# A change to a kernel

A Trainium2 kernel in raw Bass. Each change is traced through the code before it is run; then its result is given, and at the end why.

## The inputs

From the reference program:

~~~python
kernel_name = 'mk_macaron_d1_jaxref_r8_e4ce5d'
~~~

The reference program's inputs, by name, type and shape:

~~~text
L0_attn_x: float32 [2, 512, 256]
L0_attn_ln1_g: float32 [256]
L0_attn_ln1_b: float32 [256]
L0_attn_ln2_g: float32 [256]
L0_attn_ln2_b: float32 [256]
L0_attn_tm_decay: float32 [256]
L0_attn_tm_first: float32 [256]
L0_attn_tm_mk: float32 [1, 1, 256]
L0_attn_tm_mv: float32 [1, 1, 256]
L0_attn_tm_mr: float32 [1, 1, 256]
L0_attn_Wk: float32 [256, 256]
L0_attn_Wv: float32 [256, 256]
L0_attn_Wr: float32 [256, 256]
L0_attn_Wo: float32 [256, 256]
L0_attn_cm_mk: float32 [1, 1, 256]
L0_attn_cm_mr: float32 [1, 1, 256]
L0_attn_Wkey: float32 [1024, 256]
L0_attn_Wval: float32 [256, 1024]
L0_attn_Wcr: float32 [256, 256]
L0_ffn_router_w: float32 [8, 256]
L0_ffn_shared_gate: float32 [176, 256]
L0_ffn_shared_up: float32 [176, 256]
L0_ffn_shared_down: float32 [256, 176]
L0_ffn_w_gate: float32 [8, 176, 256]
L0_ffn_w_up: float32 [8, 176, 256]
L0_ffn_w_down: float32 [8, 256, 176]
~~~

## The kernel

This version passes the check below. Parts that the changes do not touch are left out, as marked.

~~~python
from contextlib import ExitStack
import concourse.bass as bass
import numpy as np
from concourse import mybir
B, S, H = 2, 512, 256
E, I, TOPK = 8, 176, 2
FF = 4 * H
P = 128
T = S // P
KH = H // P
EC = E * I // P
RUN = P // E
SC = 3
TAIL = I - P
HALF = P // 2
ROUTER_AT = TAIL
QUAD = 32
QUAD_AT = ROUTER_AT // QUAD * QUAD
MC = FF // P
SLOTS = 4
LN_OF_PASS = [0, 1, 6, 7]
LN_OF_MIX = [2, 4]
LN_OF_CHAN = [3, 5]
BLOCK_OF_LN = [0, 1, 0, 0, 1, 1, 0, 1]
EPS = 1e-5
NO_HISTORY = -1e38
TINY = 1.1754944e-38
G1, B1, G2, B2, FIRST, MIX_R, MIX_K, MIX_V, CMIX_K, CMIX_R = range(10)
NVEC = 10
def ring_steps():
    def experts(j, lo, hi):
        return [("expert", j, c) for c in range(lo, hi)]
    def shared(j, s):
        return [("shared", j, s)]
    def mix(w, b):
        return [(w, b, 0)]
    def key(b, lo, hi):
        return [("key", b, i) for i in range(lo, hi)]
# ... lines 39 to 46 left out
RING = ring_steps()
STEP = {step: n for n, step in enumerate(RING)}
ACT_READS = {"shared": 1, "expert": 1, "r": 2, "k": 0, "v": 0, "key": 2}
DVE_READS = {"shared": 1, "expert": 1, "r": 0, "k": 2, "v": 2, "key": 2}
def act_reads(n):
    return sum(ACT_READS[kind] + (kind == "shared" and i == 0) for kind, _, i in RING[:n + 1])
def dve_reads(n):
    return sum(DVE_READS[kind] for kind, _, _ in RING[:n + 1])
def macaron_kernel(nc, x_d, expert_gu_d, expert_down_d, shared_gu_d, shared_down_d,
                   rkv_d, wo_d, cr_d, key_d, val_d, vec_d, ident_d, tie_d, out_d):
    f32, f32r, bf16 = mybir.dt.float32, mybir.dt.float32r, mybir.dt.bfloat16
    ALU, ACT, AX = mybir.AluOpType, mybir.ActivationFunctionType, mybir.AxisListType
    ctx = ExitStack()
    with ctx:
        def sb(name, shape, dt=f32):
            return ctx.enter_context(nc.sbuf_tensor(name, shape, dt))
        def sem(name):
            return ctx.enter_context(nc.semaphore(name))
# ... lines 65 to 84 left out
        minus_half = sb("minus_half", [P, T])
        X = sb("X", [P, B, T, H])
        X1 = sb("X1", [P, B, T, H])
        X2 = sb("X2", [P, B, T, H])
        normed = sb("normed", [P, B, T, H])
        stats = sb("stats", [P, 8, T, 6])
        mv = sb("mv", [P, 8, T, 2])
        var_eps = sb("var_eps", [P, 8, 2, T])
        rstd = sb("rstd", [P, 8, 2, T])
        offset = sb("offset", [P, B, T])
        actT_hi = sb("actT_hi", [P, B, KH, S], f32r)
        actT_lo = sb("actT_lo", [P, B, KH, S], f32r)
        actT_bf = sb("actT_bf", [P, B, KH, S], bf16)
        hT = sb("hT", [P, KH, S + 1])
        delta = sb("delta", [P, KH, S])
        mixed = sb("mixed", [P, 3, KH, S])
        row_max = sb("row_max", [P, B, T])
# ... lines 102 to 137 left out
        bank = [ctx.enter_context(nc.psum_tensor(f"bank{n}", [P, S], f32)) for n in range(8)]
        OUT, TR = 4, 6
        def ring_bank(n, side):
            return bank[2 * side + n % 2]
        def tok(n, t):
            return bank[n + t // 2][:, (t % 2) * H:(t % 2 + 1) * H]
        def pair_of(buf, q):
            return buf[:, 2 * q:2 * q + 2, :].rearrange("p t h -> p (t h)")
# ... lines 146 to 152 left out
        GROUPS = [(0, 2), (2, 5), (5, 8), (8, 11)]
# ... lines 154 to 167 left out
        normed_ready = sem("normed_ready")
        actT_lo_ready = sem("actT_lo_ready")
        offset_ready = sem("offset_ready")
        max_ready = sem("max_ready")
        shift_ready = sem("shift_ready")
        soft_step = sem("soft_step")
        comb_ready = sem("comb_ready")
        dve_read_ring = sem("dve_read_ring")
        own_residual_ready = sem("own_residual_ready")
        inner_ready = sem("inner_ready")
        shared_inner_lo_ready = sem("shared_inner_lo_ready")
        ffn_done = sem("ffn_done")
        delta_ready = sem("delta_ready")
        mixed_ready = sem("mixed_ready")
        kv_in_lo_ready = sem("kv_in_lo_ready")
        key_in_ready = sem("key_in_ready")
        cr_in_ready = sem("cr_in_ready")
        key_in_lo_ready = sem("key_in_lo_ready")
        rwkv_ready = sem("rwkv_ready")
        silu_lo_ready = sem("silu_lo_ready")
        x2_ready = sem("x2_ready")
        y_ready = sem("y_ready")
        n2_ready = sem("n2_ready")
        shared_hi_ready = sem("shared_hi_ready")
        actT_bf_ready = sem("actT_bf_ready")
        actT_copied = sem("actT_copied")
        hT_copied = sem("hT_copied")
        exp_ready = sem("exp_ready")
        comb_all_ready = sem("comb_all_ready")
        act_read_ring = sem("act_read_ring")
# ... lines 198 to 204 left out
        key_w_hi_ready = sem("key_w_hi_ready")
        val_hi_ready = sem("val_hi_ready")
        silu_hi_ready = sem("silu_hi_ready")
        half_ready = sem("half_ready")
        rstd_ready = sem("rstd_ready")
        inner_rstd_ready = sem("inner_rstd_ready")
        halved = sem("halved")
        half_residual_ready = sem("half_residual_ready")
        key_w_lo_ready = sem("key_w_lo_ready")
        gain_ready = sem("gain_ready")
        shared_down_lo_ready = sem("shared_down_lo_ready")
        val_lo_ready = sem("val_lo_ready")
        kv_w_lo_ready = sem("kv_w_lo_ready")
        x12_ready = sem("x12_ready")
# ... lines 219 to 229 left out
        def x_half(b, h):
            return x_d[b].rearrange("(t p) h -> p t h", p=P)[:, 2 * h:2 * h + 2, :]
        @block.sync
        def _(sp):
            for h in range(2):
                sp.dma_start(X[:, 0, 2 * h:2 * h + 2, :], x_half(0, h)).then_inc(x0_loaded[h], 16)
            sp.dma_start(shared_gu, shared_gu_d).then_inc(shared_loaded, 16)
            sp.dma_start(X[:, 1, :, :], x_d[1].rearrange("(t p) h -> p t h", p=P)).then_inc(x1_loaded, 16)
            sp.dma_start(shared_down, shared_down_d).then_inc(shared_down_loaded, 16)
            sp.wait_ge(gu_loaded[1], 16)
            sp.dma_start(key_stage, key_d).then_inc(key_loaded, 16)
            sp.wait_ge(down_loaded, 16)
            sp.wait_ge(key_w_lo_ready, 4)
            sp.dma_start(val_stage, val_d).then_inc(val_loaded, 16)
            sp.dma_start(kv_stage, rkv_d[:, 1:3].rearrange("p w k m -> p (w k m)")).then_inc(kv_loaded, 16)
            sp.dma_start(r_w[:, :, :], rkv_d[:, 0]).then_inc(r_loaded, 16)
            sp.dma_start(wo_w[:, :, :], wo_d).then_inc(wo_loaded, 16)
            sp.dma_start(cr_w[:, :, :], cr_d).then_inc(cr_loaded, 16)
            for b in range(B):
                for q in range(2):
                    sp.wait_ge(ffn_done, 2 * (2 + b) + q + 1)
                    sp.dma_start(out_d[b].rearrange("(t p) h -> p t h", p=P)[:, 2 * q:2 * q + 2, :],
                                 X1[:, b, 2 * q:2 * q + 2, :]).then_inc(stored, 16)
            sp.wait_ge(stored, 16 * 2 * B)
        @block.gpsimd
        def _(pool):
            g = nc.gpsimd
            def inv_std(q, halves=range(2)):
                for h in halves:
                    tiles = slice(2 * h, 2 * h + 2)
                    pool.wait_ge(var_ready, 2 * q + h + 1)
                    g.tensor_tensor(rstd[:, q, 0, tiles], var_eps[:, q, 0, tiles], minus_half[:, tiles],
                                    ALU.pow).then_inc(rstd_ready, 1)
                if q in LN_OF_MIX:
                    g.tensor_tensor(rstd[:, q, 1, :], var_eps[:, q, 1, :], minus_half[:, :],
                                    ALU.pow).then_inc(inner_rstd_ready, 1)
            def half_residual(j):
                b = j % 2
                for h in range(2):
                    pool.wait_ge(normed_ready, T * LN_OF_PASS[j] + 2 * h + 2)
                    g.tensor_tensor(pair_of(X1[:, b], h), pair_of(normed[:, b], h),
                                    minus_half[:, 0:1].broadcast_to([P, 2 * H]), ALU.mult).then_inc(halved, 1)
                    pool.wait_ge(halved, 2 * (j - 1) + h + 1)
                    g.tensor_tensor(pair_of(X[:, b], h), pair_of(X[:, b], h), pair_of(X1[:, b], h),
                                    ALU.subtract).then_inc(half_residual_ready, 1)
            def split_key_weights():
                kh, kl = (w[:, :, :].rearrange("p k m -> p (k m)") for w in (key_hi, key_lo))
                for n in range(4):
                    cols = slice(n * S, (n + 1) * S)
                    pool.wait_ge(key_w_hi_ready, n + 1)
                    g.tensor_tensor(kl[:, cols], key_stage[:, cols], kh[:, cols].bitcast(f32),
                                    ALU.subtract).then_inc(key_w_lo_ready, 1)
            def split_value_weights():
                pool.wait_ge(val_hi_ready, 1)
                vh, vl = (w[:, :, :].rearrange("p m h -> p (m h)") for w in (val_hi, val_lo))
                for n in range(4):
                    cols = slice(n * S, (n + 1) * S)
                    g.tensor_tensor(vl[:, cols], val_stage[:, cols], vh[:, cols].bitcast(f32),
                                    ALU.subtract).then_inc(val_lo_ready, 1)
            def split_kv_weights():
                for w in range(2):
                    pool.wait_ge(kv_w_hi_ready, w + 1)
                    g.tensor_tensor(kv_lo[:, w].rearrange("p k m -> p (k m)"), kv_stage[:, w * KH * H:(w + 1) * KH * H],
                                    kv_hi[:, w].rearrange("p k m -> p (k m)").bitcast(f32),
                                    ALU.subtract).then_inc(kv_w_lo_ready, 1)
            def split_shared(j, s):
                if s == 0 and j == 1:
                    pool.wait_ge(val_lo_ready, 4)
                if s == 0 and j == 2:
                    pool.wait_ge(rstd_ready, 2 * LN_OF_PASS[3] + 1)
                pool.wait_ge(shared_inner_hi_ready, 2 * j + s + 1)
                rows = slice(HALF, P) if s == 0 else slice(0, P)
                hi = (shared_main_hi if s else shared_tail)[j % 2][rows, :]
                lo = (shared_main_lo if s else shared_tail)[j % 2][rows, :]
                g.tensor_tensor(lo, sig_f[rows, s, :], hi.bitcast(f32), ALU.subtract).then_inc(shared_inner_lo_ready, 1)
                if s == 0:
                    pool.wait_ge(shared_inner_lo_ready, 2 * j + 1)
            def r_over_b(b):
                for k in range(KH):
                    pool.wait_ge(e2_ready, 4 * b + 2 * k + 2)
                    g.tensor_tensor(e2_inv[:, k, :], e2_inv[:, k, :], sig_r[:, k, :], ALU.mult).then_inc(gain_ready, 1)
            def add_x1(b):
                pool.wait_ge(normed_ready, T * (LN_OF_CHAN[b] + 1))
                g.tensor_tensor(X2[:, b], X1[:, b], X2[:, b], ALU.add).then_inc(x12_ready, 1)
            def add_channel_mix(b):
                for q in range(2):
                    pool.wait_ge(y_ready, 2 * b + q + 1)
                    pool.wait_ge(x12_ready, b + 1)
                    g.tensor_tensor(pair_of(X[:, b], q), pair_of(sig_cr, q), pair_of(X2[:, b], q),
                                    ALU.add).then_inc(chan_done, 1)
            g.memset(minus_half[:, :], -0.5).then_inc(half_ready, 1)
            def load_gate_up(n):
                lo, hi = GROUPS[n]
                g.dma_start(expert_gu[:, lo:hi].rearrange("p c g k m -> p (c g k m)"),
                            expert_gu_d[:, lo:hi].rearrange("p c g k m -> p (c g k m)")).then_inc(gu_loaded[n], 16)
# ... lines 325 to 331 left out
            inv_std(1)
            pool.wait_ge(shared_down_hi_ready, 1)
            g.tensor_tensor(shared_down_lo[:].rearrange("p s h -> p (s h)"), shared_down,
                            shared_down_hi[:].rearrange("p s h -> p (s h)").bitcast(f32),
                            ALU.subtract).then_inc(shared_down_lo_ready, 1)
            split_key_weights()
            split_value_weights()
            for s in range(2):
                split_shared(1, s)
            inv_std(2)
            split_kv_weights()
            half_residual(1)
            r_over_b(0)
            inv_std(3)
            inv_std(4)
            add_x1(0)
            r_over_b(1)
            inv_std(5)
            add_channel_mix(0)
            inv_std(6)
            add_x1(1)
            add_channel_mix(1)
            inv_std(7, [0])
            split_shared(2, 0)
            split_shared(2, 1)
            inv_std(7, [1])
            half_residual(2)
        @block.scalar
        def _(act):
            a = nc.scalar.activation
            def filled(n, side):
                act.wait_ge(ring_filled, 2 * n + side + 1)
            def copy_actT(j):
                for k in range(KH):
                    act.wait_ge(transposed, KH * LN_OF_PASS[j] + k + 1)
                    a(actT_bf[:, j % 2, k, :], bank[TR + k][:, :], ACT.Copy).then_inc(actT_bf_ready, 1)
                for k in range(KH):
                    a(actT_hi[:, j % 2, k, :], bank[TR + k][:, :], ACT.Copy).then_inc(actT_copied, 1)
            def copy_hi(j, k):
                act.wait_ge(transposed, KH * LN_OF_PASS[j] + k + 1)
                a(actT_hi[:, j % 2, k, :], bank[TR + k][:, :], ACT.Copy).then_inc(actT_copied, 1)
            def copy_bf(j, k):
                act.wait_ge(actT_lo_ready, KH * j + k + 1)
                a(actT_bf[:, j % 2, k, :], bank[TR + k][:, :], ACT.Copy).then_inc(actT_bf_ready, 1)
            def copy_hT(i, gain, offset, chunks=range(KH)):
                for k in chunks:
                    act.wait_ge(transposed, KH * (i + 2) + k + 1)
                    if i in (1, 3):
                        act.wait_ge(mixed_ready, 3 * (i + 1))
                    if i == 2:
                        act.wait_ge(cr_in_ready, KH)
                    a(hT[:, k, 1:S + 1], bank[TR + k][:, :], ACT.Identity, bias=vec[:, offset, k:k + 1],
                      scale=vec[:, gain, k:k + 1]).then_inc(hT_copied, 1)
            def keep_inner_norm(q):
                b = BLOCK_OF_LN[q]
                act.wait_ge(offset_ready, b + 1)
                for t in range(T):
                    a(X2[:, b, t, :], X1[:, b, t, :], ACT.Identity, bias=offset[:, b, t:t + 1],
                      scale=rstd[:, q, 1, t:t + 1]).then_inc(n2_ready, 1)
            def exp_logits(j):
                act.wait_ge(shift_ready, j + 1)
                a(sig_neg[:, j % 2], shifted[:, j % 2], ACT.Sigmoid, scale=-1.0)
                a(weight[:, j % 2], shifted[:, j % 2], ACT.Sigmoid).then_inc(exp_ready, 1)
            def copy_comb(j):
                act.wait_ge(comb_spread, j + 1)
                if j >= 2:
                    act.wait_ge(inner_ready, (j - 1) * EC)
                a(comb_all[:, j % 2, :], bank[TR + 1][:, :].bitcast(bf16)[:, 0:S], ACT.Copy).then_inc(comb_all_ready, 1)
            def sigmoid_used(n):
                if n >= 2:
                    act.wait_ge(dve_read_ring, dve_reads(n - 2))
            def expert(j, c):
                n = STEP["expert", j, c]
                filled(n, 0)
                sigmoid_used(n)
                a(sig_bf[:, n % 2, :], ring_bank(n, 0)[:, :], ACT.Sigmoid).then_inc(act_read_ring, 1)
            def shared(j, s):
                n = STEP["shared", j, s]
                filled(n, 0)
                if j:
                    act.wait_ge(shared_inner_lo_ready, 2 * j - 1 + s)
                if s == 0:
                    a(logitsT[QUAD_AT:QUAD_AT + QUAD, :], ring_bank(n, 1)[QUAD_AT:QUAD_AT + QUAD, :],
                      ACT.Copy).then_inc(act_read_ring, 1)
                    a(sig_f[HALF:P, s, :], ring_bank(n, 1)[0:HALF, :], ACT.Sigmoid).then_inc(act_read_ring, 1)
                else:
                    a(sig_f[:, s, :], ring_bank(n, 0)[:, :], ACT.Sigmoid).then_inc(act_read_ring, 1)
            def round_shared(j, s):
                n = STEP["shared", j, s]
                act.wait_ge(dve_read_ring, dve_reads(n))
                if s == 0:
                    a(shared_tail[j % 2][HALF:P, :], sig_f[HALF:P, s, :], ACT.Copy)
                    a(shared_tail[j % 2][0:HALF, :], sig_f[HALF:P, s, :], ACT.Copy).then_inc(shared_inner_hi_ready, 1)
                else:
                    a(shared_main_hi[j % 2], sig_f[:, s, :], ACT.Copy).then_inc(shared_inner_hi_ready, 1)
            def r_sigmoid(b):
                n = STEP["r", b, 0]
                if b:
                    act.wait_ge(gain_ready, KH * b)
                for k in range(KH):
                    filled(n, k)
                    a(sig_r[:, k, :], ring_bank(n, k)[:, :], ACT.Sigmoid).then_inc(act_read_ring, 1)
            def load_exp_table(b):
                a(table_probe[:, b:b + 1], vec[:, G1, 0:1], ACT.Exp)
            def k_exp(b):
                n = STEP["k", b, 0]
                if b == 0:
                    act.wait_ge(shared_inner_lo_ready, 4)
                for k in range(KH):
                    act.wait_ge(dve_read_ring, dve_reads(n) - KH + k + 1)
                    a(e2[:, k, :], ww_rel[:, k, :], ACT.Exp).then_inc(e2_ready, 1)
                    a(e2_inv[:, k, :], ww_rel[:, k, :], ACT.Exp, scale=-1.0).then_inc(e2_ready, 1)
            def cr_sigmoid(b):
                for q in range(2):
                    act.wait_ge(cr_made, 2 * b + q + 1)
                    if b:
                        act.wait_ge(chan_done, 2 * b)
                    a(pair_of(sig_cr, q), bank[TR + q][:, :], ACT.Sigmoid).then_inc(sig_cr_ready, 1)
            def round_kv_in(b, w):
                if b:
                    act.wait_ge(val_step, 1)
                for k in range(KH):
                    act.wait_ge(mixed_ready, 6 * b + KH * (w + 1) + k + 1)
                    a(kv_in_hi[b][w][:, k, :], mixed[:, w + 1, k, :], ACT.Copy).then_inc(kv_in_hi_ready, 1)
            def round_key_in(b):
                for k in range(KH):
                    act.wait_ge(key_in_ready, KH * b + k + 1)
                    a(actT_hi[:, b, k, :], key_in[:, k, :], ACT.Copy).then_inc(key_in_hi_ready, 1)
            def key(b, i):
                n = STEP["key", b, i]
                if (b, i) > (0, 0):
                    act.wait_ge(silu_lo_ready, b * MC + 2 * i)
                for side in range(2):
                    m = 2 * i + side
                    filled(n, side)
                    a(sig_key[:, m % 2, :], ring_bank(n, side)[:, :], ACT.Sigmoid).then_inc(act_read_ring, 1)
                for side in range(2):
                    m = 2 * i + side
                    act.wait_ge(dve_read_ring, dve_reads(n) - 1 + side)
                    a(silu_hi[:, m % SLOTS, :], sig_key[:, side, :], ACT.Copy).then_inc(silu_hi_ready, 1)
            def round_key_weights(n):
                act.wait_ge(key_loaded, 16)
                cols = slice(n * S, (n + 1) * S)
                a(key_hi[:].rearrange("p k m -> p (k m)")[:, cols], key_stage[:, cols], ACT.Copy).then_inc(key_w_hi_ready, 1)
# ... lines 476 to 482 left out
            def experts(j, lo, hi):
                for c in range(lo, hi):
                    expert(j, c)
# ... lines 486 to 494 left out
            expert(0, 4)
            for n in range(1, 4):
                round_key_weights(n)
            shared(0, 1)
            expert(0, 5)
            copy_comb(0)
            expert(0, 6)
            copy_hi(1, 0)
            expert(0, 7)
            copy_hi(1, 1)
            expert(0, 8)
            round_shared(0, 1)
            copy_bf(1, 0)
            expert(0, 9)
            copy_bf(1, 1)
            shared(1, 0)
            expert(0, 10)
            round_shared(1, 0)
            exp_logits(1)
            shared(1, 1)
            round_shared(1, 1)
            act.wait_ge(val_loaded, 16)
            a(val_hi[:].rearrange("p m h -> p (m h)"), val_stage, ACT.Copy).then_inc(val_hi_ready, 1)
            act.wait_ge(kv_loaded, 16)
            for w in range(2):
                a(kv_hi[:, w].rearrange("p k m -> p (k m)"), kv_stage[:, w * KH * H:(w + 1) * KH * H],
                  ACT.Copy).then_inc(kv_w_hi_ready, 1)
            copy_comb(1)
            experts(1, 0, 3)
            copy_hT(0, G1, B1, [0])
            expert(1, 3)
            copy_hT(0, G1, B1, [1])
            experts(1, 4, 7)
            round_kv_in(0, 0)
            r_sigmoid(0)
            expert(1, 7)
            round_kv_in(0, 1)
            keep_inner_norm(2)
            load_exp_table(0)
            k_exp(0)
            experts(1, 8, EC)
            copy_hT(1, G2, B2)
            round_key_in(0)
            cr_sigmoid(0)
            key(0, 0)
            key(0, 1)
            copy_hT(2, G1, B1)
            round_kv_in(1, 0)
# ... lines 543 to 547 left out
            key(0, 2)
            key(0, 3)
            copy_hT(3, G2, B2)
            round_key_in(1)
            key(1, 0)
            cr_sigmoid(1)
            key(1, 1)
            key(1, 2)
            copy_actT(2)
            key(1, 3)
            shared(2, 0)
            round_shared(2, 0)
            exp_logits(2)
            shared(2, 1)
            experts(2, 0, 2)
            round_shared(2, 1)
            expert(2, 2)
            copy_comb(2)
            experts(2, 3, 6)
            copy_hi(3, 0)
            expert(2, 6)
            copy_hi(3, 1)
            expert(2, 7)
            copy_bf(3, 0)
            expert(2, 8)
            copy_bf(3, 1)
            expert(2, 9)
            shared(3, 0)
            expert(2, 10)
            round_shared(3, 0)
            exp_logits(3)
            shared(3, 1)
            round_shared(3, 1)
            copy_comb(3)
            experts(3, 0, EC)
        @block.vector
        def _(dve):
            v = nc.vector
            def filled(n, side):
                dve.wait_ge(ring_filled, 2 * n + side + 1)
            PARTS = 9
            def take_stats(q, src, tiles=range(T)):
                b = BLOCK_OF_LN[q]
                for t in tiles:
                    v.bn_stats(stats[:, q, t, :], src[:, b, t, :]).then_inc(bn_done, 1)
                for t in tiles:
                    dve.wait_ge(bn_done, T * q + t + 1)
                    v.bn_aggr(mv[:, q, t, :], stats[:, q, t, :]).then_inc(aggr_done, 1)
            def finish_half(q, h):
                tiles = slice(2 * h, 2 * h + 2)
                dve.wait_ge(aggr_done, T * q + 2 * h + 2)
                var = mv[:, q, tiles, 1]
                if q in LN_OF_MIX:
                    v.tensor_scalar(var_eps[:, q, 1, tiles], var, EPS, None, ALU.add)
                    v.tensor_scalar(var_eps[:, q, 0, tiles], var, 1.0 + EPS, EPS * EPS,
                                    ALU.mult, ALU.add).then_inc(var_ready, 1)
                else:
                    v.tensor_scalar(var_eps[:, q, 0, tiles], var, EPS, None, ALU.add).then_inc(var_ready, 1)
            def norm_half(q, src, h):
                b = BLOCK_OF_LN[q]
                dve.wait_ge(rstd_ready, 2 * q + h + 1)
                for t in (2 * h, 2 * h + 1):
                    v.tensor_scalar(normed[:, b, t, :], src[:, b, t, :], mv[:, q, t, 0:1], rstd[:, q, 0, t:t + 1],
                                    ALU.subtract, ALU.mult).then_inc(normed_ready, 1)
            def norm(q, src):
                for h in range(2):
                    norm_half(q, src, h)
            def inner_offset(q):
                dve.wait_ge(inner_rstd_ready, LN_OF_MIX.index(q) + 1)
                v.scalar_tensor_tensor(offset[:, BLOCK_OF_LN[q], :], mv[:, q, :, 0], -1.0, rstd[:, q, 1, :],
                                       ALU.mult, ALU.mult).then_inc(offset_ready, 1)
            def split_actT(j, chunks=range(KH)):
                for k in chunks:
                    dve.wait_ge(actT_copied, KH * j + k + 1)
                    v.tensor_tensor(actT_lo[:, j % 2, k, :], bank[TR + k][:, :],
                                    actT_hi[:, j % 2, k, :].bitcast(f32), ALU.subtract).then_inc(actT_lo_ready, 1)
            def shift_logits(j):
                b = j % 2
                dve.wait_ge(logits_made, j + 1)
                at = ROUTER_AT - QUAD_AT
                logits = bank[TR][:, 0:T * QUAD].rearrange("p (t q) -> p t q", q=QUAD)[:, :, at:at + E]
                v.tensor_reduce(row_max[:, b, :], logits, AX.X, ALU.max).then_inc(max_ready, 1)
                dve.wait_ge(max_ready, j + 1)
                v.tensor_tensor(shifted[:, b], logits, row_max[:, b, :].unsqueeze(2).broadcast_to([P, T, E]),
                                ALU.subtract).then_inc(shift_ready, 1)
            def combine_weights(j, lo, hi):
                b = j % 2
                w = weight[:, b]
                for part in range(lo, hi):
                    if part == 0:
                        dve.wait_ge(exp_ready, j + 1)
                        v.reciprocal(sig_neg[:, b], sig_neg[:, b]).then_inc(soft_step, 1)
                        continue
                    dve.wait_ge(soft_step, (PARTS - 1) * j + part)
                    if part == 1:
                        v.tensor_tensor(w, w, sig_neg[:, b], ALU.mult).then_inc(soft_step, 1)
                    if part == 2:
                        v.tensor_reduce(row_sum[:, b, :], w, AX.X, ALU.add).then_inc(soft_step, 1)
                    if part == 3:
                        v.reciprocal(row_inv[:, b, :], row_sum[:, b, :]).then_inc(soft_step, 1)
                    if part == 4:
                        v.tensor_tensor(w, w, row_inv[:, b, :].unsqueeze(2).broadcast_to([P, T, E]),
                                        ALU.mult).then_inc(soft_step, 1)
                    if part == 5:
                        v.tensor_tensor(pair[:, :, :, :], w.unsqueeze(2).broadcast_to([P, T, E, E]),
                                        w.unsqueeze(3).broadcast_to([P, T, E, E]), ALU.subtract).then_inc(soft_step, 1)
                    if part == 6:
                        v.tensor_tensor(beats[:, :, :, :], pair[:, :, :, :],
                                        tie[:, :, :].unsqueeze(1).broadcast_to([P, T, E, E]),
                                        ALU.is_ge).then_inc(soft_step, 1)
                    if part == 7:
                        v.tensor_reduce(rank[:, :, :], beats[:, :, :, :], AX.X, ALU.add).then_inc(soft_step, 1)
                    if part == 8:
                        if j:
                            dve.wait_ge(comb_spread, j)
                        v.scalar_tensor_tensor(comb[:, :, :, :],
                                               rank[:, :, :].unsqueeze(3).broadcast_to([P, T, E, RUN]), float(TOPK),
                                               w.unsqueeze(3).broadcast_to([P, T, E, RUN]),
                                               ALU.is_lt, ALU.mult).then_inc(comb_ready, 1)
            def expert(j, c):
                n = STEP["expert", j, c]
                dve.wait_ge(act_read_ring, act_reads(n))
                filled(n, 1)
                v.tensor_tensor(inner[:, c, :], sig_bf[:, n % 2, :], ring_bank(n, 1)[:, :],
                                ALU.mult).then_inc(dve_read_ring, 1)
            def shared(j, s):
                n = STEP["shared", j, s]
                dve.wait_ge(act_read_ring, act_reads(n))
                filled(n, 1)
                rows = slice(HALF, P) if s == 0 else slice(0, P)
                v.tensor_tensor(sig_f[rows, s, :], sig_f[rows, s, :], ring_bank(n, 1)[rows, :],
                                ALU.mult).then_inc(dve_read_ring, 1)
            def split_shared(j, s):
                dve.wait_ge(shared_inner_hi_ready, 2 * j + s + 1)
                rows = slice(HALF, P) if s == 0 else slice(0, P)
                hi = (shared_main_hi if s else shared_tail)[j % 2][rows, :]
                lo = (shared_main_lo if s else shared_tail)[j % 2][rows, :]
                v.tensor_tensor(lo, sig_f[rows, s, :], hi.bitcast(f32), ALU.subtract).then_inc(shared_inner_lo_ready, 1)
            def times_comb(j, lo, hi):
                dve.wait_ge(comb_all_ready, j + 1)
                dve.wait_ge(dve_read_ring, dve_reads(STEP["expert", j, hi - 1]))
                v.tensor_tensor(inner[:, lo:hi, :], inner[:, lo:hi, :],
                                comb_all[:, j % 2, :].unsqueeze(1).broadcast_to([P, hi - lo, S]),
                                ALU.mult).then_inc(inner_ready, hi - lo)
            def half_residual(j, q):
                b = j % 2
                dve.wait_ge(normed_ready, T * LN_OF_PASS[j] + 2 * q + 2)
                v.scalar_tensor_tensor(pair_of(X[:, b], q), pair_of(normed[:, b], q), 0.5, pair_of(X[:, b], q),
                                       ALU.mult, ALU.add).then_inc(own_residual_ready, 1)
            def finish_ffn(j, q):
                b = j % 2
                dve.wait_ge(down_made, 2 * j + q + 1)
                if j in (0, 3):
                    dve.wait_ge(own_residual_ready, (j == 3) * 2 + q + 1)
                else:
                    dve.wait_ge(half_residual_ready, 2 * (j - 1) + q + 1)
                v.scalar_tensor_tensor(pair_of(X1[:, b], q), bank[OUT + q][:, :], 0.5,
                                       pair_of(X[:, b], q), ALU.mult, ALU.add).then_inc(ffn_done, 1)
                if j < 2:
                    dve.wait_ge(ffn_done, 2 * j + q + 1)
                    take_stats(LN_OF_MIX[j], X1, (2 * q, 2 * q + 1))
                    finish_half(LN_OF_MIX[j], q)
            deltas = [0]
            def take_delta(chunks=range(KH)):
                for k in chunks:
                    deltas[0] += 1
                    dve.wait_ge(hT_copied, deltas[0])
                    v.tensor_tensor(delta[:, k, :], hT[:, k, 1:S + 1], hT[:, k, 0:S], ALU.subtract).then_inc(delta_ready, 1)
            def mix_into(dst, m, k):
                return v.scalar_tensor_tensor(dst, delta[:, k, :], vec[:, m, k:k + 1], hT[:, k, 0:S], ALU.mult, ALU.add)
# ... lines 718 to 725 left out
            def split_kv_in(b, w):
                for k in range(KH):
                    dve.wait_ge(kv_in_hi_ready, (2 * b + w) * KH + k + 1)
                    v.tensor_tensor(kv_in_lo[b][w][:, k, :], mixed[:, w + 1, k, :],
                                    kv_in_hi[b][w][:, k, :].bitcast(f32), ALU.subtract).then_inc(kv_in_lo_ready, 1)
# ... lines 731 to 741 left out
            def wkv_part(b):
                n = STEP["v", b, 0]
                for k in range(KH):
                    filled(n, k)
                    dve.wait_ge(e2_ready, 4 * b + 2 * k + 1)
                    v.tensor_tensor(e2[:, k, :], e2[:, k, :], ring_bank(n, k)[:, :], ALU.mult).then_inc(dve_read_ring, 1)
            def rwkv_part(b, chunks=range(KH)):
                n = STEP["v", b, 0]
                for k in chunks:
                    dve.wait_ge(dve_read_ring, dve_reads(n) - KH + k + 1)
                    dve.wait_ge(gain_ready, KH * b + k + 1)
                    v.tensor_tensor(rwkv[:, k, :], e2[:, k, :], e2_inv[:, k, :], ALU.mult).then_inc(rwkv_ready, 1)
# ... lines 754 to 761 left out
            def mix_key(b):
                for k in range(KH):
                    dve.wait_ge(delta_ready, KH * (2 * b + 1) + k + 1)
                    mix_into(key_in[:, k, :], CMIX_K, k).then_inc(key_in_ready, 1)
            def mix_cr(b):
                if b:
                    dve.wait_ge(cr_made, 2 * b)
                for k in range(KH):
                    dve.wait_ge(delta_ready, KH * (2 * b + 1) + k + 1)
                    mix_into(cr_in[:, k, :], CMIX_R, k).then_inc(cr_in_ready, 1)
            def split_key_in(b):
                for k in range(KH):
                    dve.wait_ge(key_in_hi_ready, KH * b + k + 1)
                    v.tensor_tensor(actT_lo[:, b, k, :], key_in[:, k, :], actT_hi[:, b, k, :].bitcast(f32),
                                    ALU.subtract).then_inc(key_in_lo_ready, 1)
# ... lines 777 to 790 left out
            def split_silu(b, i):
                for side in range(2):
                    m = 2 * i + side
                    dve.wait_ge(silu_hi_ready, b * MC + m + 1)
                    v.tensor_tensor(silu_lo[:, m % SLOTS, :], sig_key[:, side, :],
                                    silu_hi[:, m % SLOTS, :].bitcast(f32), ALU.subtract).then_inc(silu_lo_ready, 1)
            def gate_value(b, q):
                dve.wait_ge(val_made, 2 * b + q + 1)
                dve.wait_ge(sig_cr_ready, 2 * b + q + 1)
                s = pair_of(sig_cr, q)
                v.tensor_tensor(s, s, bank[OUT + q][:, :], ALU.mult).then_inc(y_ready, 1)
            def finish_chan(b, q):
                dve.wait_ge(chan_done, 2 * b + q + 1)
                take_stats(LN_OF_PASS[2 + b], X, (2 * q, 2 * q + 1))
                finish_half(LN_OF_PASS[2 + b], q)
            def experts(j, lo, hi):
                for c in range(lo, hi):
                    expert(j, c)
# ... lines 809 to 817 left out
            v.tensor_tensor(shared_gu_lo[:].rearrange("p s k m -> p (s k m)"), shared_gu,
                            shared_gu_hi[:].rearrange("p s k m -> p (s k m)").bitcast(f32),
                            ALU.subtract).then_inc(shared_lo_ready, 1)
            split_actT(0)
            experts(0, 0, 2)
            dve.wait_ge(x1_loaded, 16)
            take_stats(1, X)
            for h in range(2):
                finish_half(1, h)
            shared(0, 0)
            expert(0, 2)
            shift_logits(0)
            half_residual(0, 0)
            expert(0, 3)
            combine_weights(0, 0, 4)
            expert(0, 4)
            dve.wait_ge(ident_loaded, 16)
            v.tensor_copy(ident_bf[:, :], ident[:, :]).then_inc(consts_ready, 1)
            combine_weights(0, 4, 6)
            dve.wait_ge(tie_loaded, 16)
            combine_weights(0, 6, PARTS)
            dve.wait_ge(vec_loaded, 16)
            v.tensor_scalar(first_rel[:, :], vec[:, FIRST, :], -NO_HISTORY, None, ALU.add).then_inc(consts_ready, 1)
            shared(0, 1)
            expert(0, 5)
# ... lines 843 to 852 left out
            expert(0, 10)
            shift_logits(1)
            times_comb(0, 4, 8)
            shared(1, 1)
            times_comb(0, 8, EC)
            combine_weights(1, 0, PARTS)
            half_residual(0, 1)
            finish_ffn(0, 0)
            finish_ffn(0, 1)
            expert(1, 0)
            norm_half(2, X1, 0)
            expert(1, 1)
            norm_half(2, X1, 1)
# ... lines 866 to 955 left out
            times_comb(2, 6, EC)
            shared(3, 1)
            combine_weights(3, 0, PARTS)
            split_shared(3, 0)
            split_shared(3, 1)
            finish_ffn(2, 0)
            half_residual(3, 0)
            half_residual(3, 1)
            finish_ffn(2, 1)
            experts(3, 0, 4)
            times_comb(3, 0, 3)
            experts(3, 4, 7)
            times_comb(3, 3, 6)
            experts(3, 7, 10)
# ... lines 970 to 975 left out
        def _(pe):
# ... lines 977 to 995 left out
            def transpose_ln(q):
# ... lines 997 to 1001 left out
                    pe.wait_ge(x2_ready, q - 1)
                if q in (4, 6):
                    pe.wait_ge(sig_cr_ready, q - 2)
                for k in range(KH):
                    for t in range(T):
                        if k == 0:
                            pe.wait_ge(normed_ready, T * q + t + 1)
                        last = nc.tensor.transpose(bank[TR + k][:, t * P:(t + 1) * P],
                                                   normed[:, b, t, k * P:(k + 1) * P], ident[:, :])
                    last.then_inc(transposed, 1)
            def transpose_logits(j):
                rows = slice(QUAD_AT, QUAD_AT + QUAD)
                pe.wait_ge(act_read_ring, act_reads(STEP["shared", j, 0]) - 1)
# ... lines 1015 to 1027 left out
            def split_product(out, w_hi, w_lo, x_hi, x_lo):
                for k in range(KH):
                    for i, (w, x) in enumerate(((w_hi, x_hi), (w_hi, x_lo), (w_lo, x_hi))):
                        last = mm(out, w(k), x(k), start=(k == 0 and i == 0), stop=(k == KH - 1 and i == 2))
                return last
            def expert(j, c):
                n = STEP["expert", j, c]
                if j == 0 and c in [lo for lo, _ in GROUPS]:
                    pe.wait_ge(gu_loaded[[lo for lo, _ in GROUPS].index(c)], 16)
                pe.wait_ge(actT_bf_ready, KH * (j + 1))
                for side in range(2):
                    ring_free(n, side)
                    for k in range(KH):
                        last = mm(ring_bank(n, side)[:, :], expert_gu[:, c, side, k, :], actT_bf[:, j % 2, k, :],
                                  start=(k == 0), stop=(k == KH - 1))
                    last.then_inc(ring_filled, 1)
            def shared(j, s):
                n = STEP["shared", j, s]
                pe.wait_ge(actT_lo_ready, KH * (j + 1))
                for side in range(2) if s else [1]:
                    ring_free(n, side)
                    chunk = 1 + side if s else 0
                    split_product(ring_bank(n, side)[:, :],
                                  lambda k: shared_gu_hi[:, chunk, k, :], lambda k: shared_gu_lo[:, chunk, k, :],
                                  lambda k: actT_hi[:, j % 2, k, :], lambda k: actT_lo[:, j % 2, k, :],
                                  ).then_inc(ring_filled, 1 if s else 2)
            def down(j, q):
                for t in (2 * q, 2 * q + 1):
                    down_tile(j, t)
# ... lines 1057 to 1123 left out
            def key(b, i):
                n = STEP["key", b, i]
                if b == 0 and i == 0:
                    pe.wait_ge(key_w_lo_ready, 4)
                pe.wait_ge(key_in_lo_ready, KH * (b + 1))
                for side in range(2):
                    ring_free(n, side)
                    ms = slice((2 * i + side) * P, (2 * i + side + 1) * P)
                    split_product(ring_bank(n, side)[:, :], lambda k: key_hi[:, k, ms], lambda k: key_lo[:, k, ms],
                                  lambda k: actT_hi[:, b, k, :], lambda k: actT_lo[:, b, k, :]).then_inc(ring_filled, 1)
# ... lines 1134 to 1153 left out
            def experts(j, lo, hi):
                for c in range(lo, hi):
                    expert(j, c)
# ... lines 1157 to 1238 left out
def _channels_first(w):
    w = np.ascontiguousarray(w.T)
    return np.ascontiguousarray(w.reshape(w.shape[0] // P, P, w.shape[1]).transpose(1, 0, 2))
def kernel(**inputs):
# ... lines 1243 to 1278 left out
    args = [nc.dram_tensor(n, v.shape, mybir.dt.from_np(v.dtype), kind="ExternalInput").ap() for n, v in arrays.items()]
    args.append(nc.dram_tensor("result", (B, S, H), mybir.dt.float32, kind="ExternalOutput").ap())
# ... lines 1281 to 1284 left out
~~~

## The check

Each version is built for the chip and then run in the instruction-level simulator with its race detector on. The run must end, and the outputs must be finite and agree with the reference within bounds. A version can fail by a data race, a semaphore race, a deadlock, NaN or inf, wrong values, a read of memory that it has not written, or a refusal by the build. The simulator fills memory that was never written with NaN and refuses most reads of bytes that still belong to an earlier tile. The race detector takes semaphore waits and drains, with what follows from them, as order. Queue order serves between TensorE's matmuls and transposes, except in the row-tile case below; on another engine it does not order a compute instruction's write after an earlier compute instruction's read, whatever the distance. It also counts as data races, when nothing orders them, two engines on one PSUM bank and 32-partition quadrant, reads included; two matmuls from different row tiles of one tiling mode into one bank and quadrant; and two Pool instructions in which different Q7 cores both read or both write the same 16 partitions, the cores being counted from each operand's start partition. A wait on an engine's compute instruction covers its earlier compute instructions. Most reads of SBUF or PSUM bytes last written under another tensor's name are refused, padding included.

## Change 1, to the kernel above

~~~diff
--- before.py
+++ after.py
@@ -24,6 +24,7 @@
 BLOCK_OF_LN = [0, 1, 0, 0, 1, 1, 0, 1]
 EPS = 1e-5
 NO_HISTORY = -1e38
+ACT_NORMS = {1: (1, 3), 2: (1, 3), 6: (1, 3), 7: (1, 3)}
 TINY = 1.1754944e-38
 G1, B1, G2, B2, FIRST, MIX_R, MIX_K, MIX_V, CMIX_K, CMIX_R = range(10)
 NVEC = 10
@@ -52,6 +53,12 @@
     return sum(ACT_READS[kind] + (kind == "shared" and i == 0) for kind, _, i in RING[:n + 1])
 def dve_reads(n):
     return sum(DVE_READS[kind] for kind, _, _ in RING[:n + 1])
+def act_normed(q, t):
+    return sum(n < q or u <= t for n, tiles in ACT_NORMS.items() if n <= q for u in tiles)
+def dve_normed(q, t):
+    return T * q + t + 1 - act_normed(q, t)
+def offsets_made(q, h):
+    return sum(2 for n in range(q) if n in ACT_NORMS or n in LN_OF_PASS) + h + 1
 def macaron_kernel(nc, x_d, expert_gu_d, expert_down_d, shared_gu_d, shared_down_d,
                    rkv_d, wo_d, cr_d, key_d, val_d, vec_d, ident_d, tie_d, out_d):
     f32, f32r, bf16 = mybir.dt.float32, mybir.dt.float32r, mybir.dt.bfloat16
@@ -92,6 +99,9 @@
         var_eps = sb("var_eps", [P, 8, 2, T])
         rstd = sb("rstd", [P, 8, 2, T])
         offset = sb("offset", [P, B, T])
+        neg_mean_rstd = sb("neg_mean_rstd", [P, 8, T])
+        residual_scale = sb("residual_scale", [P, 4, T])
+        residual_offset = sb("residual_offset", [P, 4, T])
         actT_hi = sb("actT_hi", [P, B, KH, S], f32r)
         actT_lo = sb("actT_lo", [P, B, KH, S], f32r)
         actT_bf = sb("actT_bf", [P, B, KH, S], bf16)
@@ -173,7 +183,6 @@
         soft_step = sem("soft_step")
         comb_ready = sem("comb_ready")
         dve_read_ring = sem("dve_read_ring")
-        own_residual_ready = sem("own_residual_ready")
         inner_ready = sem("inner_ready")
         shared_inner_lo_ready = sem("shared_inner_lo_ready")
         ffn_done = sem("ffn_done")
@@ -188,6 +197,8 @@
         x2_ready = sem("x2_ready")
         y_ready = sem("y_ready")
         n2_ready = sem("n2_ready")
+        act_normed_ready = sem("act_normed_ready")
+        half_residual_ready = sem("half_residual_ready")
         shared_hi_ready = sem("shared_hi_ready")
         actT_bf_ready = sem("actT_bf_ready")
         actT_copied = sem("actT_copied")
@@ -208,8 +219,8 @@
         half_ready = sem("half_ready")
         rstd_ready = sem("rstd_ready")
         inner_rstd_ready = sem("inner_rstd_ready")
-        halved = sem("halved")
-        half_residual_ready = sem("half_residual_ready")
+        offset_made = sem("offset_made")
+        residual_scale_ready = sem("residual_scale_ready")
         key_w_lo_ready = sem("key_w_lo_ready")
         gain_ready = sem("gain_ready")
         shared_down_lo_ready = sem("shared_down_lo_ready")
@@ -260,18 +271,23 @@
                     pool.wait_ge(var_ready, 2 * q + h + 1)
                     g.tensor_tensor(rstd[:, q, 0, tiles], var_eps[:, q, 0, tiles], minus_half[:, tiles],
                                     ALU.pow).then_inc(rstd_ready, 1)
+                    residual_scalars(q, h)
                 if q in LN_OF_MIX:
                     g.tensor_tensor(rstd[:, q, 1, :], var_eps[:, q, 1, :], minus_half[:, :],
                                     ALU.pow).then_inc(inner_rstd_ready, 1)
-            def half_residual(j):
-                b = j % 2
-                for h in range(2):
-                    pool.wait_ge(normed_ready, T * LN_OF_PASS[j] + 2 * h + 2)
-                    g.tensor_tensor(pair_of(X1[:, b], h), pair_of(normed[:, b], h),
-                                    minus_half[:, 0:1].broadcast_to([P, 2 * H]), ALU.mult).then_inc(halved, 1)
-                    pool.wait_ge(halved, 2 * (j - 1) + h + 1)
-                    g.tensor_tensor(pair_of(X[:, b], h), pair_of(X[:, b], h), pair_of(X1[:, b], h),
-                                    ALU.subtract).then_inc(half_residual_ready, 1)
+            def residual_scalars(q, h):
+                tiles = slice(2 * h, 2 * h + 2)
+                if q in ACT_NORMS or q in LN_OF_PASS:
+                    pool.wait_ge(rstd_ready, 2 * q + h + 1)
+                    g.scalar_tensor_tensor(neg_mean_rstd[:, q, tiles], mv[:, q, tiles, 0], -1.0, rstd[:, q, 0, tiles],
+                                           ALU.mult, ALU.mult).then_inc(offset_made, 1)
+                if q in LN_OF_PASS:
+                    j = LN_OF_PASS.index(q)
+                    g.tensor_scalar(residual_scale[:, j, tiles], rstd[:, q, 0, tiles], 0.5, 1.0,
+                                    ALU.mult, ALU.add).then_inc(residual_scale_ready, 1)
+                    pool.wait_ge(offset_made, offsets_made(q, h))
+                    g.tensor_scalar(residual_offset[:, j, tiles], neg_mean_rstd[:, q, tiles], 0.5, None,
+                                    ALU.mult).then_inc(residual_scale_ready, 1)
             def split_key_weights():
                 kh, kl = (w[:, :, :].rearrange("p k m -> p (k m)") for w in (key_hi, key_lo))
                 for n in range(4):
@@ -309,7 +325,7 @@
                     pool.wait_ge(e2_ready, 4 * b + 2 * k + 2)
                     g.tensor_tensor(e2_inv[:, k, :], e2_inv[:, k, :], sig_r[:, k, :], ALU.mult).then_inc(gain_ready, 1)
             def add_x1(b):
-                pool.wait_ge(normed_ready, T * (LN_OF_CHAN[b] + 1))
+                pool.wait_ge(normed_ready, dve_normed(LN_OF_CHAN[b], T - 1))
                 g.tensor_tensor(X2[:, b], X1[:, b], X2[:, b], ALU.add).then_inc(x12_ready, 1)
             def add_channel_mix(b):
                 for q in range(2):
@@ -340,7 +356,6 @@
                 split_shared(1, s)
             inv_std(2)
             split_kv_weights()
-            half_residual(1)
             r_over_b(0)
             inv_std(3)
             inv_std(4)
@@ -355,7 +370,6 @@
             split_shared(2, 0)
             split_shared(2, 1)
             inv_std(7, [1])
-            half_residual(2)
         @block.scalar
         def _(act):
             a = nc.scalar.activation
@@ -388,6 +402,21 @@
                 for t in range(T):
                     a(X2[:, b, t, :], X1[:, b, t, :], ACT.Identity, bias=offset[:, b, t:t + 1],
                       scale=rstd[:, q, 1, t:t + 1]).then_inc(n2_ready, 1)
+            def norm_tile(q, src, t):
+                b = BLOCK_OF_LN[q]
+                act.wait_ge(offset_made, offsets_made(q, t // 2))
+                a(normed[:, b, t, :], src[:, b, t, :], ACT.Identity, bias=neg_mean_rstd[:, q, t:t + 1],
+                  scale=rstd[:, q, 0, t:t + 1]).then_inc(act_normed_ready, 1)
+            def half_residual(j, tiles=range(T)):
+                b = j % 2
+                for t in tiles:
+                    q = LN_OF_PASS[j]
+                    act.wait_ge(normed_ready, dve_normed(q, t))
+                    if q in ACT_NORMS:
+                        act.wait_ge(act_normed_ready, act_normed(q, t))
+                    act.wait_ge(residual_scale_ready, 4 * j + 2 * (t // 2) + 2)
+                    a(X[:, b, t, :], X[:, b, t, :], ACT.Identity, bias=residual_offset[:, j, t:t + 1],
+                      scale=residual_scale[:, j, t:t + 1]).then_inc(half_residual_ready, 1)
             def exp_logits(j):
                 act.wait_ge(shift_ready, j + 1)
                 a(sig_neg[:, j % 2], shifted[:, j % 2], ACT.Sigmoid, scale=-1.0)
@@ -498,6 +527,8 @@
             shared(0, 1)
             expert(0, 5)
             copy_comb(0)
+            norm_tile(1, X, 1)
+            norm_tile(1, X, 3)
             expert(0, 6)
             copy_hi(1, 0)
             expert(0, 7)
@@ -505,8 +536,10 @@
             expert(0, 8)
             round_shared(0, 1)
             copy_bf(1, 0)
+            half_residual(0, (0, 1))
             expert(0, 9)
             copy_bf(1, 1)
+            half_residual(0, (2, 3))
             shared(1, 0)
             expert(0, 10)
             round_shared(1, 0)
@@ -520,7 +553,11 @@
                 a(kv_hi[:, w].rearrange("p k m -> p (k m)"), kv_stage[:, w * KH * H:(w + 1) * KH * H],
                   ACT.Copy).then_inc(kv_w_hi_ready, 1)
             copy_comb(1)
-            experts(1, 0, 3)
+            expert(1, 0)
+            norm_tile(2, X1, 1)
+            expert(1, 1)
+            norm_tile(2, X1, 3)
+            expert(1, 2)
             copy_hT(0, G1, B1, [0])
             expert(1, 3)
             copy_hT(0, G1, B1, [1])
@@ -533,6 +570,7 @@
             load_exp_table(0)
             k_exp(0)
             experts(1, 8, EC)
+            half_residual(1)
             copy_hT(1, G2, B2)
             round_key_in(0)
             cr_sigmoid(0)
@@ -551,6 +589,8 @@
             round_key_in(1)
             key(1, 0)
             cr_sigmoid(1)
+            norm_tile(6, X, 1)
+            norm_tile(6, X, 3)
             key(1, 1)
             key(1, 2)
             copy_actT(2)
@@ -562,8 +602,11 @@
             experts(2, 0, 2)
             round_shared(2, 1)
             expert(2, 2)
+            norm_tile(7, X, 1)
             copy_comb(2)
-            experts(2, 3, 6)
+            expert(2, 3)
+            norm_tile(7, X, 3)
+            experts(2, 4, 6)
             copy_hi(3, 0)
             expert(2, 6)
             copy_hi(3, 1)
@@ -571,6 +614,7 @@
             copy_bf(3, 0)
             expert(2, 8)
             copy_bf(3, 1)
+            half_residual(2)
             expert(2, 9)
             shared(3, 0)
             expert(2, 10)
@@ -579,7 +623,10 @@
             shared(3, 1)
             round_shared(3, 1)
             copy_comb(3)
-            experts(3, 0, EC)
+            for c in range(T):
+                expert(3, c)
+                half_residual(3, [c])
+            experts(3, T, EC)
         @block.vector
         def _(dve):
             v = nc.vector
@@ -607,6 +654,8 @@
                 b = BLOCK_OF_LN[q]
                 dve.wait_ge(rstd_ready, 2 * q + h + 1)
                 for t in (2 * h, 2 * h + 1):
+                    if t in ACT_NORMS.get(q, ()):
+                        continue
                     v.tensor_scalar(normed[:, b, t, :], src[:, b, t, :], mv[:, q, t, 0:1], rstd[:, q, 0, t:t + 1],
                                     ALU.subtract, ALU.mult).then_inc(normed_ready, 1)
             def norm(q, src):
@@ -689,18 +738,10 @@
                 v.tensor_tensor(inner[:, lo:hi, :], inner[:, lo:hi, :],
                                 comb_all[:, j % 2, :].unsqueeze(1).broadcast_to([P, hi - lo, S]),
                                 ALU.mult).then_inc(inner_ready, hi - lo)
-            def half_residual(j, q):
-                b = j % 2
-                dve.wait_ge(normed_ready, T * LN_OF_PASS[j] + 2 * q + 2)
-                v.scalar_tensor_tensor(pair_of(X[:, b], q), pair_of(normed[:, b], q), 0.5, pair_of(X[:, b], q),
-                                       ALU.mult, ALU.add).then_inc(own_residual_ready, 1)
             def finish_ffn(j, q):
                 b = j % 2
                 dve.wait_ge(down_made, 2 * j + q + 1)
-                if j in (0, 3):
-                    dve.wait_ge(own_residual_ready, (j == 3) * 2 + q + 1)
-                else:
-                    dve.wait_ge(half_residual_ready, 2 * (j - 1) + q + 1)
+                dve.wait_ge(half_residual_ready, T * j + 2 * q + 2)
                 v.scalar_tensor_tensor(pair_of(X1[:, b], q), bank[OUT + q][:, :], 0.5,
                                        pair_of(X[:, b], q), ALU.mult, ALU.add).then_inc(ffn_done, 1)
                 if j < 2:
@@ -827,7 +868,6 @@
             shared(0, 0)
             expert(0, 2)
             shift_logits(0)
-            half_residual(0, 0)
             expert(0, 3)
             combine_weights(0, 0, 4)
             expert(0, 4)
@@ -856,7 +896,6 @@
             shared(1, 1)
             times_comb(0, 8, EC)
             combine_weights(1, 0, PARTS)
-            half_residual(0, 1)
             finish_ffn(0, 0)
             finish_ffn(0, 1)
             expert(1, 0)
@@ -959,8 +998,6 @@
             split_shared(3, 0)
             split_shared(3, 1)
             finish_ffn(2, 0)
-            half_residual(3, 0)
-            half_residual(3, 1)
             finish_ffn(2, 1)
             experts(3, 0, 4)
             times_comb(3, 0, 3)
@@ -1005,7 +1042,9 @@
                 for k in range(KH):
                     for t in range(T):
                         if k == 0:
-                            pe.wait_ge(normed_ready, T * q + t + 1)
+                            pe.wait_ge(normed_ready, dve_normed(q, t))
+                            if q in ACT_NORMS:
+                                pe.wait_ge(act_normed_ready, act_normed(q, t))
                         last = nc.tensor.transpose(bank[TR + k][:, t * P:(t + 1) * P],
                                                    normed[:, b, t, k * P:(k + 1) * P], ident[:, :])
                     last.then_inc(transposed, 1)
~~~

### Trace

1. Hunks in order.
   - Constants: `ACT_NORMS` gives tiles 1 and 3 of LN 1, 2, 6, 7 to ScalarE. Helpers `act_normed`, `dve_normed` and `offsets_made` are added.
   - SBUF: `neg_mean_rstd` [P,8,4], `residual_scale` and `residual_offset` [P,4,4].
   - Semaphores: `own_residual_ready` and `halved` go. `act_normed_ready`, `offset_made` and `residual_scale_ready` come. `half_residual_ready` moves.
   - Pool: `inv_std` calls `residual_scalars`, Pool `half_residual` goes, and the `add_x1` count changes.
   - ScalarE: `norm_tile` and `half_residual` are added, with call sites in passes 0 to 3.
   - VectorE: `norm_half` skips tiles, its `half_residual` goes, and `finish_ffn` has one wait.
   - TensorE: `transpose_ln` waits on two counts.

2. Space. The new tensors take 128 + 64 + 64 = 256 bytes per partition. The full total cannot be formed from the printed lines, and the growth is small. Semaphores grow by one net.

3. VectorE norm counts.
   - q=0 gives `dve_normed` 1,2,3,4.
   - q=1: t=0 gives 4+1-0=5, t=1 gives 6-1=5, t=2 gives 7-1=6, t=3 gives 8-2=6. VectorE makes tiles 0 and 2, reaching 5 and 6.
   - q=2 gives 7,7,8,8. q=3 gives 9 to 12, q=4 ends at 16, q=5 at 20.
   - q=6 gives 21,21,22,22 and q=7 gives 23,23,24,24. The real total is 32-8=24.
   - `act_normed`: q=1 t=1 is 1, t=3 is 2; q=2 ends at 4, q=6 at 6, q=7 at 8. ScalarE issues them in that order.

4. Does `offsets_made` match Pool's order? Members are q=0,1,2,6,7, giving 1,2 / 3,4 / 5,6 / 7,8 / 9,10. The calls run `inv_std(1)`, `(2)`, `(3)`, `(4)`, `(5)`, `(6)`, `(7,[0])`, `(7,[1])`; 3, 4 and 5 add nothing. `inv_std(0)` is in left-out Pool lines, but it must come first for `rstd_ready` 1. `residual_scale_ready` gains 2 per half: 2,4 / 6,8 / 10,12 / 14,16, equal to `4 * j + 2 * (t // 2) + 2`.

5. Pool's own dependencies. The Trainium skill's GPSIMD reference says that consecutive Pool instructions are no barrier between Q7 cores. `neg_mean_rstd` reads `rstd` after `pool.wait_ge(rstd_ready, 2 * q + h + 1)`, and the residual scale sits behind that same wait. `residual_offset` waits for `offset_made`. All operands start at partition 0, so each core keeps its partitions. `mv` comes from VectorE `bn_aggr`; `finish_half` waits `aggr_done` before raising `var_ready`, on which Pool waits.

6. Are the new Pool instructions legal? Operands are fp32 in SBUF with immediates, so the PSUM ban is not touched. `g.scalar_tensor_tensor` is new on Pool: the old Pool residual used two `tensor_tensor` calls, with a broadcast `minus_half`, where this form would have taken one. That leaves a doubt about support. The Trainium skill does not say that Pool lacks it; the doubt stays open as builder behaviour.

7. Arithmetic. X·(1+0.5·rstd) + 0.5·(-mean·rstd) = X + 0.5·(X-mean)·rstd, as before. `norm_tile` gives X·rstd - mean·rstd, equal up to rounding. Identity is table filler, so no set switch is forced.

8. `norm_tile(1, X, 1)` waits `offset_made` 3. Pool gets there from `var_ready` 3, raised after VectorE's `dve.wait_ge(x1_loaded, 16)`, so X is loaded. `normed[:,1]` had no earlier content. ScalarE has passed `copy_comb(0)`; LN 1's transposes refill bank TR+1 afterwards and wait for ScalarE's two tiles, which come before `copy_hi(1, 0)`. No cycle.

9. `norm_tile(2, X1, 1)` waits 5, hence `var_ready` 5, after `finish_ffn(0, 0)`. Could VectorE be stuck? It runs `finish_ffn(0,0)` and `(0,1)` before `expert(1, 0)`. Those need `half_residual_ready` 2 and 4, raised before ScalarE's `shared(1, 0)`. Pool first needs `key_w_hi_ready`, `val_hi_ready` and `shared_inner_hi_ready` 4, all raised earlier on ScalarE. It proceeds. The old LN 0 data in `normed[:,0,1]` was read by transposes that ScalarE waited for when making actT of pass 0; the VectorE residual reader is gone.

10. In-place writes of X by ScalarE.
    - j=0: `normed_ready` t+1 shows that VectorE's read of the tile is done.
    - j=1: t=1 waits for 5 and `act_normed_ready` 1, so ScalarE's own earlier read is also covered by a semaphore. t=3 waits 6 and 2.
    - j=2: t=1 waits 21 and 5. j=3: t=3 waits 24 and 8.
    - `finish_ffn` waits T·j+2q+2: 2,4,6,8,10,12,14,16, matching four increments per pass.

11. Removed waits on X1. Pool used X1 as scratch after `add_x1`. Now `finish_ffn(2, 0)` overwrites X1[:,0], which Pool's `add_x1(0)` read. Is that write ordered? ScalarE's `half_residual(2)` waits for `residual_scale_ready` 10, raised in `inv_std(6)` after `add_x1(0)`; VectorE then waits for `half_residual_ready` 10. The order carries over. For b=1, `inv_std(7)` follows `add_x1(1)`. ScalarE's reads of X1 in `norm_tile(2)` and `keep_inner_norm(2)` precede the same increments.

12. Other overwrites of `normed`. LN 6 on ScalarE replaces LN 3 data after `copy_hT(1)` waited for both transposes. LN 7 replaces LN 5 data after `copy_hT(3)`. VectorE's LN 3 overwrite of ScalarE's LN 2 tiles follows `hT_copied`, which follows `transposed`. `add_x1` waits for 12 and 20, the last norms of LN 3 and LN 5.

13. Deadlock at LN 6. ScalarE stops at `norm_tile(6, X, 1)` before `key(1, 1)`, needing `finish_chan(0, 0)` on VectorE. `cr_sigmoid(1)` has already waited `chan_done` 2, so Pool's `add_channel_mix(0)` is complete. Whether VectorE reaches `finish_chan(0, q)` before its own key (1,1) work lies in left-out lines 866 to 955.

14. Deadlock at LN 7. `norm_tile(7, X, 1)` needs `var_ready` 15 after ScalarE's `expert(2, 2)`. Tile 3 needs `inv_std(7, [1])`, which stands behind `split_shared(2, 1)`; that waits `shared_inner_hi_ready` 6, raised by `round_shared(2, 1)` before `expert(2, 2)`. The place of `finish_chan(1, q)` on VectorE is left out. Nothing printed closes a cycle.

15. Tail. `half_residual(3, [c])` after each `expert(3, c)` waits only on old norms and scales. `finish_ffn(2, q)` needs 10 and 12, raised before `expert(2, 9)`. TensorE's two waits per tile cover both writers.

16. Weighing. Counts, orders and values agree in the printed lines. The riskiest new access is the in-place ScalarE write of X, closed by `act.wait_ge(act_normed_ready, act_normed(q, t))` with `normed_ready`. Remaining doubts are Pool's acceptance of `scalar_tensor_tensor`, then the unseen place of `finish_chan`. A pass is expected, with refusal by the build the main alternative.

Verdict before the run: it passes the check (chance of passing: 57 in 100).

### Result

The version was refused by the build.

~~~text
ValueError: I-84: Engine Pool is invalid for TensorScalarPtr instruction. Must be DVE. A scalar_tensor_tensor runs only on the Vector engine (DVE), and the compiler refuses the program. Use nc.vector.scalar_tensor_tensor
  line 265, in macaron_kernel: @block.gpsimd
  line 344, in _: inv_std(0)
  line 274, in inv_std: residual_scalars(q, h)
  line 282, in residual_scalars: g.scalar_tensor_tensor(neg_mean_rstd[:, q, tiles], mv[:, q, tiles, 0], -1.0, rstd[:, q, 0, tiles],
~~~

## Trying a fix

Step 6 raised this fault as a doubt. The I-84 refusal of Pool at line 282, reached from `inv_std(0)` at line 344, settles it: `g.scalar_tensor_tensor` runs only on VectorE. Pool must form `neg_mean_rstd` in two accepted instructions, with a semaphore wait between them.

~~~diff
--- before.py
+++ after.py
@@ -221,4 +221,5 @@
         inner_rstd_ready = sem("inner_rstd_ready")
         offset_made = sem("offset_made")
+        mean_negated = sem("mean_negated")
         residual_scale_ready = sem("residual_scale_ready")
         key_w_lo_ready = sem("key_w_lo_ready")
@@ -280,6 +281,9 @@
                 if q in ACT_NORMS or q in LN_OF_PASS:
                     pool.wait_ge(rstd_ready, 2 * q + h + 1)
-                    g.scalar_tensor_tensor(neg_mean_rstd[:, q, tiles], mv[:, q, tiles, 0], -1.0, rstd[:, q, 0, tiles],
-                                           ALU.mult, ALU.mult).then_inc(offset_made, 1)
+                    g.tensor_scalar(neg_mean_rstd[:, q, tiles], mv[:, q, tiles, 0], -1.0, None,
+                                    ALU.mult).then_inc(mean_negated, 1)
+                    pool.wait_ge(mean_negated, offsets_made(q, h))
+                    g.tensor_tensor(neg_mean_rstd[:, q, tiles], neg_mean_rstd[:, q, tiles], rstd[:, q, 0, tiles],
+                                    ALU.mult).then_inc(offset_made, 1)
                 if q in LN_OF_PASS:
                     j = LN_OF_PASS.index(q)
~~~

The only printed `scalar_tensor_tensor` on Pool is gone. `mean_negated` rises once per half in the order of `offset_made`, so `offsets_made(q, h)` is its exact count, and the product is unchanged. One semaphore is added and no SBUF. The refusal may have hidden Pool's refusal of `tensor_scalar`, which two other new lines also use, or a cycle around `norm_tile(6, X, 1)` or `norm_tile(7, X, 3)` through left-out VectorE lines. A pass is more likely than not. Chance of passing: 72 in 100.

The patched version failed with a data race.

~~~text
RaceCondition: Serialization hazard (Pool instruction with Q7 core 4 reading SBUF partitions 64-79 then Pool instruction with Q7 core 0 reading SBUF partitions 64-79): the earlier instruction is Pool instruction #83 and engine Pool is only synchronized with Pool instructions through #81 when the current instruction issues; two Q7 cores both reading, or both writing, the same 16 SBUF partitions at the same time can corrupt data and hang the Pool engine (seen on trn2 hardware). Make the Pool engine wait for the earlier instruction's completion before it issues the current one.
Earlier instruction:
[cut]
~~~

### A second try, on top of the first

The first fault is gone: Pool now builds, and a second one that it hid shows. The message sets Pool #83, where core 4 reads partitions 64-79, against a later one where core 0 does, with Pool synchronized only through #81; its instruction listing is cut. Cores count from the start partition, and `split_shared(2, 0)`, on `slice(HALF, P)`, is the fitting start at 64. Its wait `rstd_ready` 15 once covered `inv_std(7, [0])`. The change's `residual_scalars` now adds instructions after that `pow`. Its last wait, `offset_made`, covers the product, likely #81, but not `residual_scale` and `residual_offset`, likely #82 and #83. The repair must wait for the last of them: `residual_scale_ready` 4 * 3 + 2 = 14. `split_shared(1, 0)` remains covered by `val_lo_ready` 4.

~~~diff
--- before.py
+++ after.py
@@ -317,5 +317,5 @@
                     pool.wait_ge(val_lo_ready, 4)
                 if s == 0 and j == 2:
-                    pool.wait_ge(rstd_ready, 2 * LN_OF_PASS[3] + 1)
+                    pool.wait_ge(residual_scale_ready, 4 * 3 + 2)
                 pool.wait_ge(shared_inner_hi_ready, 2 * j + s + 1)
                 rows = slice(HALF, P) if s == 0 else slice(0, P)
~~~

Seven halves precede or equal LN 7's first, each raising `residual_scale_ready` by 2, so 14 is reached exactly by `residual_offset` and covers all earlier Pool instructions. The next pair is held by `shared_inner_lo_ready` 5. Every new Pool operand starts at partition 0. No deadlock comes from waiting on Pool's own finished queue. The run got as far as pass 2, which favours the build; a later race, or a stall in left-out lines, remains possible. Chance of passing: 82 in 100.

The patched version passed the check.

The run confirms both repairs together; it was a run in the simulator, and the patched version was not run on a chip. The fault is cured: Pool forms the product in two accepted instructions, and `residual_scale_ready` 14 orders `split_shared(2, 0)` behind them. Given up is the overlap of Pool's instructions across these waits. Matching #81 to #83 with instructions was a guess, because the left-out Pool lines 325 to 331 enter that count.

## Why change 1 failed

The rule for the refusal comes from the message: a `scalar_tensor_tensor` is for the Vector engine only. Operand memory, shapes and semaphore values play no part. Before the change Pool's printed compute lines used only `tensor_tensor` and `memset`.

The second rule is the check's: two Pool instructions whose different Q7 cores both read, or both write, the same 16 partitions need a wait or an explicit drain between them, the cores being counted from each operand's start partition. The Trainium skill's GPSIMD reference adds that consecutive Pool instructions are no barrier between Q7 cores. Before the change the `pow` was the last instruction of `inv_std(7, [0])`, so the wait for its `rstd_ready` increment left nothing uncovered ahead of `split_shared(2, 0)`.

On a chip. The build refuses this version, so no program exists and nothing reaches a chip.

The trace in hindsight. Step 6 reached the right line and asked whether `g.scalar_tensor_tensor` is legal on Pool, then left it open as builder behaviour. Step 16 forecast a pass in spite of that.

The printed code leaned the other way. The removed Pool `half_residual` spent two `tensor_tensor` calls, a broadcast `minus_half` and a `halved` wait on work that VectorE's version did in one `v.scalar_tensor_tensor`. `inner_offset` computes a negated product of the same form on VectorE with that instruction. This is strong evidence, not proof; the rule itself must be known.

Step 5 is also incomplete. The new instructions do start at partition 0, but `split_shared(2, 0)`, which follows them on Pool, starts at partition 64, and step 5 did not ask what its kept wait still covered. The build's refusal hid this until the first try's run.

The counts in steps 3, 4 and 10 recount correctly. The orders in steps 9, 11 and 12 agree with the printed lines, except that VectorE's LN 3 norm, on which part of step 12 rests, and ScalarE's making of pass 0's actT, on which the end of step 9 rests, lie in left-out lines. The possible deadlocks of steps 13 and 14 did not show in the patched version, which keeps those ScalarE calls.

To carry over. When a change puts a new kind of compute instruction on Pool, settle first whether that engine accepts it: `scalar_tensor_tensor` is for the Vector engine only. An existing two-instruction detour on Pool for work that VectorE does in one is a warning. When instructions are added behind one that a later wait covers, check that the wait still reaches the last of them, above all where the next Pool operand starts at another partition.
